# A change to a kernel

A Trainium2 kernel in raw Bass. Each change is traced through the code before it is run; then its result is given, and at the end why.

## The inputs

From the reference program:

~~~python
kernel_name = 'mk_prb_d4_jaxref_r8_6b454a'
~~~

The reference program's inputs, by name, type and shape:

~~~text
L0_attn_query: float32 [16, 256, 128]
L0_attn_Wq: float32 [128, 128]
L0_attn_bq: float32 [128]
L0_attn_Wk: float32 [128, 128]
L0_attn_bk: float32 [128]
L0_attn_Wv: float32 [128, 128]
L0_attn_bv: float32 [128]
L0_attn_Wo: float32 [128, 128]
L0_attn_bo: float32 [128]
L0_ffn_w12: float32 [8, 512, 128]
L0_ffn_w3: float32 [8, 128, 256]
L0_ffn_gate_w: float32 [8, 128]
L1_attn_u: float32 [128]
L1_attn_w: float32 [128]
L1_attn_tmk: float32 [128]
L1_attn_tmv: float32 [128]
L1_attn_tmr: float32 [128]
L1_attn_Wk: float32 [128, 128]
L1_attn_Wv: float32 [128, 128]
L1_attn_Wr: float32 [128, 128]
L1_attn_Wo: float32 [128, 128]
L1_attn_bo: float32 [128]
L1_ffn_gate_W: float32 [128, 8]
L1_ffn_gate_b: float32 [8]
L1_ffn_expert_W: float32 [8, 128, 128]
L1_ffn_expert_b: float32 [8, 128]
L2_attn_Wq: float32 [1024, 128]
L2_attn_Wk: float32 [1024, 128]
L2_attn_Wv: float32 [1024, 128]
L2_attn_Wa: float32 [1024, 128]
L2_attn_ba: float32 [1024]
L2_attn_Wb: float32 [16, 128]
L2_attn_bb: float32 [16]
L2_attn_Wg: float32 [16, 128]
L2_attn_bg: float32 [16]
L2_attn_WaR: float32 [1024, 128]
L2_attn_baR: float32 [1024]
L2_attn_Wo: float32 [128, 1024]
L2_attn_ln_w: float32 [128]
L2_attn_ln_b: float32 [128]
L2_ffn_n1_w: float32 [128]
L2_ffn_n2_w: float32 [128]
L2_ffn_wq: float32 [128, 128]
L2_ffn_wk: float32 [128, 128]
L2_ffn_wv: float32 [128, 128]
L2_ffn_wo: float32 [128, 128]
L2_ffn_qn_w: float32 [8]
L2_ffn_kn_w: float32 [8]
L2_ffn_gate_w: float32 [4, 128]
L2_ffn_e0_up: float32 [256, 128]
L2_ffn_e0_down: float32 [128, 256]
L2_ffn_e1_w1: float32 [256, 128]
L2_ffn_e1_w2: float32 [256, 128]
L2_ffn_e1_down: float32 [128, 256]
L2_ffn_e2_l1: float32 [256, 128]
L2_ffn_e2_l2: float32 [256, 256]
L2_ffn_e2_l3: float32 [256, 256]
L2_ffn_e2_l4: float32 [128, 256]
L2_ffn_e3_down: float32 [128, 128]
L2_ffn_e3_up: float32 [256, 128]
L2_ffn_e3_out: float32 [128, 256]
L3_attn_Wq: float32 [128, 1024]
L3_attn_Wk: float32 [128, 1024]
L3_attn_Wv: float32 [128, 1024]
L3_attn_Wf: float32 [128, 1024]
L3_attn_Wb: float32 [128, 16]
L3_attn_A_log: float32 [16]
L3_attn_dt_bias: float32 [1024]
L3_attn_Wg: float32 [128, 1024]
L3_attn_bg: float32 [1024]
L3_attn_Wo: float32 [1024, 128]
L3_attn_norm_w: float32 [64]
L3_ffn_Wqkv: float32 [6, 128, 3072]
L3_ffn_q_scale: float32 [6, 64]
L3_ffn_k_scale: float32 [6, 64]
L3_ffn_Wo: float32 [6, 1024, 128]
L3_ffn_ln_g: float32 [6, 128]
L3_ffn_ln_b: float32 [6, 128]
L3_ffn_W1: float32 [6, 128, 682]
L3_ffn_b1: float32 [6, 682]
L3_ffn_W2: float32 [6, 341, 128]
L3_ffn_b2: float32 [6, 128]
~~~

## The kernel

This version passes the check below. Parts that the changes do not touch are left out, as marked.

~~~python
from contextlib import ExitStack
import concourse.bass as bass
from concourse import mybir
import numpy as np
F32 = mybir.dt.float32
U32 = mybir.dt.uint32
ALU = mybir.AluOpType
ACT = mybir.ActivationFunctionType
AX = mybir.AxisListType.X
P = 128
B, T, D = 16, 256, 128
N = B * T
BLK = 512
NBLK = N // BLK
TILES = N // P
HEADS = 16
NEG = -1.0e30
HD = 64
INNER = HEADS * HD
PAIRS = HEADS // 2
class Stage:
# ... lines 22 to 30 left out
                def _(sp):
                    for s in self.sems:
                        self.nc.sync.sem_clear(s)
        return self.ctx.__exit__(*e)
    def sb(self, name, shape, dt=F32):
        return self.ctx.enter_context(self.nc.sbuf_tensor(f"{self.name}_{name}", shape, dt))
    def ps(self, name, shape, dt=F32):
        return self.ctx.enter_context(self.nc.psum_tensor(f"{self.name}_{name}", shape, dt))
    def sem(self, name):
        s = self.ctx.enter_context(self.nc.semaphore(f"{self.name}_{name}"))
        self.sems.append(s)
        return s
class Chain:
    def __init__(self, eng, sem, per_turn=0, turn=0):
        self.eng, self.sem, self.per_turn, self.turn, self.n = eng, sem, per_turn, turn, 0
    def link(self, ins):
        ins.then_inc(self.sem, 1)
        self.n += 1
# ... lines 49 to 54 stand in the diff
    return ap.to_broadcast(shape)
class Pack:
    def __init__(self):
        self.at, self.n, self.rows = {}, 0, {}
    def add(self, name, rows, cols):
        self.at[name] = (self.n, rows, cols)
        self.n += cols
    def of(self, tile, name):
        a, rows, cols = self.at[name]
# ... lines 64 to 66 left out
    for name, rows, cols in pieces:
        p.add(name, rows, cols)
    return p
def load_pack(nc, st, dram, tile, name):
    landed = st.sem(name + "_landed")
    with nc.Block() as blk:
        @blk.sync
        def _(sp):
            sp.dma_start(tile[:], dram).then_inc(landed, 16)
            sp.wait_ge(landed, 16)
def layer_norm(nc, name, src, dst, mean_w, eps_col, gain=None, shift=None):
    with Stage(nc, name) as st:
        sq = st.sb("sq", [P, N])
        mean_ps = st.ps("mean", [P, 2, BLK])
        var_ps = st.ps("var", [P, 2, BLK])
        std = st.sb("std", [P, 2, BLK])
        mean_ready, centered, squared = st.sem("mean_ready"), st.sem("centered"), st.sem("squared")
# ... lines 84 to 86 left out
        with nc.Block() as blk:
# ... lines 88 to 101 left out
            def _(dve):
# ... lines 103 to 109 left out
                with dve.Fori(0, NBLK // 2) as i:
                    c = Chain(dve, dve_step, 2 + 2 * extra, i)
                    for k in range(2):
                        dve.wait_ge(std_ready, 2 * i + k + 3)
                        c.link(nc.vector.reciprocal(std[:, k, :], std[:, k, :]))
                        cols = dst[:, block(2 * i + k)]
# ... lines 116 to 122 left out
            def _(act):
# ... lines 124 to 129 left out
                with act.Fori(0, NBLK // 2) as i:
                    for k in range(2):
                        act.wait_ge(var_ready, 2 * i + k + 1)
                        act.wait_ge(normed, 2 * i + k + 1)
                        nc.scalar.activation(std[:, k, :], var_ps[:, k, :], ACT.Sqrt,
                                             bias=eps_col).then_inc(std_ready, 1)
# ... lines 136 to 138 left out
    W = lambda n: L0.of(w, n)
# ... lines 140 to 142 left out
        neg, pos = st.sb("neg", [P, 2, D]), st.sb("pos", [P, 2, D])
# ... lines 144 to 152 left out
        numden_ready, ctx_ready, o_ready, added, dve_step = (
            st.sem(n) for n in ("numden_ready", "ctx_ready", "o_ready", "added", "dve_step"))
# ... lines 155 to 159 left out
                    nc.tensor.matmul(q_ps[:], W("wq"), xb[:], start=True, stop=True)
# ... lines 161 to 174 left out
            def _(act):
                with act.Fori(0, B) as b:
                    act.wait_ge(added, b + 1)
                    nc.scalar.activation(xb[:], g.xn[:, bass.ds(b * T, T)], ACT.Copy).then_inc(xb_ready, 1)
                    act.wait_ge(min_ready, b + 1)
                    nc.scalar.activation(qpos[:], q_ps[:], ACT.Relu, bias=W("bq"))
                    nc.scalar.activation(pos[:], kv_ps[:, :, 0:D], ACT.Relu)
                    nc.scalar.activation(kv[:, :, D:2 * D], kv_ps[:, :, D:2 * D], ACT.Copy)
                    nc.scalar.activation(qneg[:], qneg[:], ACT.Exp)
                    nc.scalar.activation(neg[:], neg[:], ACT.Exp).then_inc(exp_ready, 1)
# ... lines 185 to 213 left out
    before = g.c("before%d" % E).rearrange("p (a e) -> p a e", a=1).to_broadcast([P, TILES, E * E])
# ... lines 215 to 249 left out
            def _(act):
                act.wait_ge(exp_in, 1)
                nc.scalar.activation(s[:], s[:], ACT.Exp).then_inc(exp_out, 1)
            @blk.vector
            def _(dve):
                c = Chain(dve, dve_step)
                c.link(nc.vector.memset(prob_t[:], 0.0))
                dve.wait_ge(scores_ready, 1)
                weigh(dve, c, s_ps, s, mask, prob, t_gt, t_eq, rank, one, exp_in, exp_out)
                nc.vector.sem_inc(prob_ready, 1)
                for half in range(2):
                    dve.wait_ge(turned, half + 1)
                    nc.vector.tensor_copy(prob_t[0:E, half * 2048:(half + 1) * 2048].rearrange("p (a n) -> p a n", a=4),
                                          p_ps[:]).then_inc(moved, 1)
# ... lines 264 to 299 left out
                            nc.tensor.matmul(pr_ps[:, e % 2, :], g.c("pick8").rearrange("k (e m) -> k e m", e=8)[:, e, :],
                                             prob_t[:, block(i)], start=True, stop=True)
# ... lines 302 to 313 left out
            def _(act):
                with act.Fori(0, NBLK) as i:
                    for u in range(UNITS):
                        act.wait_ge(up_ready, i * UNITS + u + 1)
                        act.wait_ge(hid_ready, i * UNITS + u + 1)
                        nc.scalar.activation(sil[:, u % 2, :], h_ps[:, u % 2, 0, :], ACT.Silu).then_inc(silu_ready, 1)
# ... lines 320 to 339 left out
    W = lambda n: L1.of(w, n)
    with Stage(nc, "l1a") as st:
        xs, om = st.sb("xs", [P, T]), st.sb("om", [P, 3])
# ... lines 343 to 352 left out
            def _(pe):
                with pe.Fori(0, B) as i:
                    pe.wait_ge(mixed, i + 1)
                    pe.wait_ge(sig_done, i + 1)
                    for n, wn in enumerate(("wk", "wv", "wr")):
                        mm = nc.tensor.matmul(kvr_ps[:, n, 0:T], W(wn), mixs[:, n, :] if n == 2 else mix[:, n, :],
                                              start=True, stop=True)
                    mm.then_inc(kvr_ready, 1)
                    pe.wait_ge(wr_ready, i + 1)
                    nc.tensor.matmul(o_ps[:], W("wo"), wr[:], start=True, stop=True).then_inc(o_ready, 1)
            @blk.scalar
            def _(act):
                with act.Fori(0, B) as i:
                    act.wait_ge(mixed, i + 1)
                    nc.scalar.activation(mixs[:, 2, :], mix[:, 2, :], ACT.Sigmoid).then_inc(sig_done, 1)
                    act.wait_ge(args_ready, i + 1)
                    nc.scalar.activation(e1[:], e1x[:], ACT.Exp)
                    nc.scalar.activation(e2[:], e2x[:], ACT.Exp).then_inc(exps_ready, 1)
# ... lines 371 to 422 left out
def linear_experts(nc, g, w, prob_t):
    EW = L1.of(w, "ew").rearrange("p (e n) -> p e n", e=8)
    with Stage(nc, "l1f") as st:
# ... lines 426 to 429 left out
        with nc.Block() as blk:
# ... lines 431 to 437 left out
                        nc.tensor.matmul(pr_ps[:, e % 2, :], g.c("pick8").rearrange("k (e m) -> k e m", e=8)[:, e, :], pb,
                                         start=True, stop=True).then_inc(comb_ready, 1)
# ... lines 440 to 448 left out
            def _(dve):
                nc.vector.sem_inc(scaled, 2)
                nc.vector.sem_inc(out_used, 1)
                with dve.Fori(0, NBLK) as i:
# ... lines 453 to 460 left out
                    nc.vector.sem_inc(out_used, 1)
                    c.close()
L2A = layout([("wk", P, INNER), ("wq", P, INNER), ("wv", P, INNER), ("wa", P, INNER), ("war", P, INNER),
              ("wbg", P, 2 * HEADS), ("wo", P, PAIRS * D), ("lnw", P, 1), ("lnb", P, 1),
              ("ba", P, INNER), ("bbg", P, 2 * HEADS),
              ("cum", P, P), ("ends", P, 8), ("keep", P, 4 * P), ("keep_r", P, 3 * P)])
CH = 32
# ... lines 468 to 493 stand in the diff
        O = at(8)
        v = st.sb("v", [P, INNER])
        km, kmr = st.sb("km", [P, INNER]), st.sb("kmr", [P, INNER])
        TS = st.sb("TS", [P, PAIRS, 3, P])
        TR = st.sb("TR", [P, PAIRS, 2, P])
        KS, KR = st.sb("KS", [P, PAIRS, 2, P]), st.sb("KR", [P, PAIRS, 2, P])
# ... lines 500 to 516 stand in the diff
                 "o_flipped", "ot_ready", "y_ready", "added", "dve_step", "zeroed", "pe_go", "dve_go")
        S = {n: st.sem(n) for n in names}
# ... lines 519 to 536 stand in the diff
                pe.wait_ge(S["flip_used"], 7 * t + n + 1)
# ... lines 538 to 570 stand in the diff
                    pe.wait_ge(S["y_added"], 32 * t + 8 * p_)
                    pe.wait_ge(S["nl_moved"], 32 * t + 8 * p_)
# ... lines 573 to 583 left out
                for l in range(5):
                    for wv in range(2):
# ... lines 586 to 592 left out
                        for ch in range(4):
                            Nm, Lm = NL[:, wv, 0, ch, :], NL[:, wv, 1, ch, :]
                            cols = slice(ch * P, (ch + 1) * P)
# ... lines 596 to 609 left out
            def whole(bank0, h, lhs, rhs, stop):
                f, par = divmod(h, 2)
                return nc.tensor.matmul(big[:, bank0 + par, f * HD:(f + 1) * HD], lhs, rhs[:, h * HD:(h + 1) * HD], start=False, stop=stop)
            def solve(chain0, out):
# ... lines 614 to 616 left out
                                          start=True, stop=True)
# ... lines 618 to 629 stand in the diff
                by_batch(4, h, TS, 2, SS, "open")
                mm = whole(4, h, A[:, h, 1, :], U, True)
            mm.then_inc(S["s3"], 1)
# ... lines 633 to 640 stand in the diff
                by_batch(4, h, TS, 1, SS, "open")
# ... lines 642 to 645 left out
            def update(k_, u_, out):
                for h in range(HEADS):
                    f, par = divmod(h, 2)
                    for b in range(GB):
                        rows, cols = slice(32 * b, 32 * b + 32), slice(h * HD, (h + 1) * HD)
                        mm = nc.tensor.matmul(big[par * HD:(par + 1) * HD, b, f * HD:(f + 1) * HD], k_[rows, cols], u_[rows, cols],
# ... lines 652 to 654 left out
            pe.wait_ge(S["s_added"], t + 1)
# ... lines 656 to 661 stand in the diff
            pe.wait_ge(S["ot_ready"], t + 1)
# ... lines 663 to 690 stand in the diff
                for n, dst in enumerate(dsts):
                    act.wait_ge(S["flipped"], 7 * t + n0 + n + 1)
                    turned = big[:, 4:6, :].rearrange("p c (f n) -> p (c f) n", n=P)
                    if dst is KS or dst is KR:
                        nc.scalar.activation(dst[0:HD, :, 0, :], turned[0:HD], ACT.Copy)
                        nc.scalar.activation(dst[HD:P, :, 1, :], turned[HD:P], ACT.Copy).then_inc(S["flip_used"], 1)
                    else:
                        nc.scalar.activation(dst, turned, ACT.Copy).then_inc(S["flip_used"], 1)
# ... lines 699 to 702 left out
            for p_ in range(PAIRS // 2):
                for l in range(4):
                    for wv in range(2):
# ... lines 706 to 708 left out
                        if l < 3:
                            src, dst = big[:, 3 * wv:3 * wv + 2, :], NL[:, wv].rearrange("p m c n -> p m (c n)")
# ... lines 711 to 720 stand in the diff
            ins.then_inc(S["o_ready"], 1)
            act.wait_ge(S["o_flipped"], t + 1)
            nc.scalar.activation(OT, big[:, 6:8, :].rearrange("p c (f n) -> p (c f) n", n=P), ACT.Copy).then_inc(S["ot_ready"], 1)
        def pool_tile(pool, t):
            pool.wait_ge(S["kn_ready"], t + 1)
            for s, (k_, wait_flip) in enumerate(((km, None), (kmr, 7 * t + 4))):
                pool.wait_ge(S["e_ready"], 2 * t + s + 1)
                nc.gpsimd.tensor_tensor(k_[:], kn, em, ALU.mult).then_inc(S["pool_made"], 1)
# ... lines 729 to 765 stand in the diff
            nc.vector.tensor_tensor(heads(X), heads(v[:]), by_head(bgm[:, 0, :]), ALU.mult)
            for p_ in range(PAIRS // 2):
                for wv in range(2):
                    f = 2 * p_ + wv
                    dve.wait_ge(S["mats_ready"], 8 * t + f + 1)
                    nc.vector.sem_inc(S["dve_go"], 1)
                    for par in range(2):
# ... lines 773 to 778 left out
                        ins = nc.vector.copy_predicated(AR[:, h, :], keep_r[:, 1, :], b[:, 1, :])
                    ins.then_inc(S["masked"], 1)
                    dve.wait_ge(S["masked"], 8 * t + f + 1)
                    nc.vector.tensor_tensor(Y[:, f], NL[:, wv, 0], g.c("ident").unsqueeze(1).to_broadcast([P, 4, P]), ALU.add).then_inc(S["y_start"], 1)
                for l in range(1, 5):
                    for wv in range(2):
                        f = 2 * p_ + wv
                        dve.wait_ge(S["lev_ready"], 40 * t + 10 * p_ + 2 * l + wv + 1)
                        yf = Y[:, f].rearrange("p c n -> p (c n)")
# ... lines 788 to 845 stand in the diff
              ("e3a", P, P), ("e3b", P, 2 * P), ("e3d", P, 2 * D)])
QUADS = HEADS // 4
def rms_norm(nc, name, src, dst, mean_w, eps_col, weight):
    with Stage(nc, name) as st:
        sq, root = st.sb("sq", [P, 2, BLK]), st.sb("root", [P, 2, BLK])
        ms_ps = st.ps("ms", [P, 2, BLK])
        squared, ms_ready, root_ready, normed, step = (st.sem(n) for n in ("squared", "ms_ready", "root_ready", "normed", "step"))
        with nc.Block() as blk:
            @blk.tensor
            def _(pe):
                with pe.Fori(0, NBLK // 2) as i:
                    for k in range(2):
                        pe.wait_ge(squared, 2 * i + k + 1)
                        pe.wait_ge(root_ready, 2 * i + k + 1)
                        nc.tensor.matmul(ms_ps[:, k, :], mean_w, sq[:, k, :], start=True, stop=True).then_inc(ms_ready, 1)
            @blk.scalar
            def _(act):
                nc.scalar.sem_inc(root_ready, 2)
                with act.Fori(0, NBLK // 2) as i:
                    for k in range(2):
                        nc.scalar.activation(sq[:, k, :], src[:, block(2 * i + k)], ACT.Square).then_inc(squared, 1)
                    for k in range(2):
                        act.wait_ge(ms_ready, 2 * i + k + 1)
                        act.wait_ge(normed, 2 * i + k + 1)
                        nc.scalar.activation(root[:, k, :], ms_ps[:, k, :], ACT.Sqrt, bias=eps_col).then_inc(root_ready, 1)
            @blk.vector
            def _(dve):
                nc.vector.sem_inc(normed, 2)
                with dve.Fori(0, NBLK // 2) as i:
                    c = Chain(dve, step, 2, i)
                    for k in range(2):
                        dve.wait_ge(root_ready, 2 * i + k + 3)
                        c.link(nc.vector.reciprocal(root[:, k, :], root[:, k, :]))
                        nc.vector.scalar_tensor_tensor(out=dst[:, block(2 * i + k)], in0=src[:, block(2 * i + k)], scalar=weight,
                                                       in1=root[:, k, :], op0=ALU.mult, op1=ALU.mult).then_inc(normed, 1)
                    c.close()
def causal_attention(nc, g, w, h):
    W = lambda n: L2F.of(w, n)
    with Stage(nc, "l2h") as st:
        hb = st.sb("hb", [P, T])
        raw = st.sb("raw", [P, 2, 2 * T])
        sq, root = st.sb("sq", [P, 2, 2 * T]), st.sb("root", [P, 2, 2 * T])
# ... lines 888 to 895 left out
        big = st.ps("big", [P, 8, BLK])
# ... lines 897 to 899 left out
        S = {n: st.sem(n) for n in names}
# ... lines 901 to 907 left out
                        mm = nc.tensor.matmul(big[:, 7, t * P:(t + 1) * P], hb[:, t * P:(t + 1) * P], W("wv"), start=True, stop=True)
# ... lines 909 to 992 left out
                nc.vector.sem_inc(S["added"], 1)
# ... lines 994 to 1030 left out
                    nc.vector.sem_inc(S["added"], 1)
# ... lines 1032 to 1050 left out
def mixed_experts(nc, g, w, xf, prob_t):
    W = lambda n: L2F.of(w, n)
    part = lambda n, k: W(n)[:, k * P:(k + 1) * P]
    CHUNKS = [
# ... lines 1055 to 1062 left out
    at = {c[0]: n for n, c in enumerate(CHUNKS)}
    OUTS = [n for n, c in enumerate(CHUNKS) if c[3]]
    NC, NO = len(CHUNKS), len(OUTS)
    RING = 4
    with Stage(nc, "l2m") as st:
        hid = st.sb("hid", [P, NC, BLK])
        big = st.ps("big", [P, 8, BLK])
        up_ready, hid_ready, scaled, used, spread, out_used, step = (
            st.sem(n) for n in ("up_ready", "hid_ready", "scaled", "used", "spread", "out_used", "step"))
        with nc.Block() as blk:
            @blk.tensor
            def _(pe):
                with pe.Fori(0, NBLK) as i:
# ... lines 1076 to 1093 left out
                            nc.tensor.matmul(big[:, 6 + e % 2, :], g.c("pick8").rearrange("k (e m) -> k e m", e=8)[:, expert, :],
                                             prob_t[:, block(i)], start=True, stop=True).then_inc(spread, 1)
                    def down(m):
                        wn, k = CHUNKS[OUTS[m]][3]
# ... lines 1098 to 1111 left out
            def _(act):
                nc.scalar.sem_inc(hid_ready, RING)
                with act.Fori(0, NBLK) as i:
                    for n, (name, products, expert, out) in enumerate(CHUNKS):
                        act.wait_ge(up_ready, NC * i + n + 1)
                        if n == 0:
                            act.wait_ge(out_used, i + 1)
                        nc.scalar.activation(hid[:, n, :], big[:, n % RING, :], ACT.Silu if expert == 1 else ACT.Gelu).then_inc(hid_ready, 1)
            @blk.vector
            def _(dve):
                nc.vector.sem_inc(out_used, 1)
                with dve.Fori(0, NBLK) as i:
                    c = Chain(dve, step, 2 + 1 + 1, i)
                    xs = g.x[:, block(i)]
# ... lines 1126 to 1133 left out
                    for r in range(32, P, 32):
                        xr = g.x[r:r + 32, block(i)]
                        ins = nc.vector.tensor_tensor(xr, xr, big[r:r + 32, 5, :], ALU.add)
                    c.link(ins)
                    nc.vector.sem_inc(out_used, 1)
# ... lines 1139 to 1142 left out
L3A = layout([("wq", P, INNER), ("wk", P, INNER), ("wv", P, INNER), ("wf", P, INNER), ("wg", P, INNER),
              ("wb", P, HEADS), ("wo", P, PAIRS * D), ("dt", P, PAIRS), ("bg", P, PAIRS), ("a_log", P, HEADS),
              ("norm_w", P, 1)])
# ... lines 1146 to 1154 stand in the diff
    with Stage(nc, "l3a") as st:
        dmask = st.sb("dmask", [P, HEADS, T])
# ... lines 1157 to 1167 left out
        big = st.ps("big", [P, 8, BLK])
# ... lines 1169 to 1173 left out
        S = {n: st.sem(n) for n in names}
# ... lines 1175 to 1200 left out
                nc.tensor.matmul(big[:, c, :], xb[:, par, t * P:(t + 1) * P], W("wv")[:, c * BLK:(c + 1) * BLK],
                                 start=True, stop=True).then_inc(S["v_ready"], 1)
# ... lines 1203 to 1299 left out
        def act_turn(act, a, par, last=False):
# ... lines 1301 to 1351 left out
            nc.vector.tensor_tensor(xs, xs, big[:, 7, 0:T], ALU.add).then_inc(S["added"], 1)
# ... lines 1353 to 1439 left out
            def _(pool):
                pool_v(pool, 0)
                pool_turn(pool, 0, first=True)
                pool_turn(pool, 1)
                with pool.Fori(2, B - 1) as a:
                    pool_turn(pool, a)
                pool_turn(pool, B - 1, last=True)
                for f in range(PAIRS):
                    pool_units(pool, B, f, slice(2, 3))
                    pool_final(pool, B - 1, f)
# ... lines 1450 to 1460 left out
                    ins = nc.vector.tensor_tensor(dmask[:, h, :], dmask[:, h, :], g.c("earlier"), ALU.mult)
# ... lines 1462 to 1480 left out
QN = 96
def window_attention(nc, g, w, layer):
    W = lambda n: L3W.of(w, n)
# ... lines 1484 to 1492 left out
        ss, rn, unit = (st.sb(n, [P, 2, 2, T]) for n in ("ss", "rn", "unit"))
# ... lines 1494 to 1500 left out
        big = st.ps("big", [P, 8, BLK])
# ... lines 1502 to 1505 left out
        S = {n: st.sem(n) for n in names}
# ... lines 1507 to 1526 left out
            nc.tensor.matmul(big[:, c, :], xb[:, par, KT[t]:KT[t] + P], W("wv")[:, c * BLK:(c + 1) * BLK],
                             start=True, stop=True).then_inc(S["v_ready"], 1)
# ... lines 1529 to 1637 left out
        def act_turn_of(act, a, par, last=False):
# ... lines 1639 to 1688 left out
            nc.vector.tensor_tensor(ys, ys, big[:, 7, 0:T], ALU.add).then_inc(S["added"], 1)
# ... lines 1690 to 1718 left out
                nc.gpsimd.tensor_tensor(ks[:, f % 4, :], rot[:, f % 2, 1, 0, :], rot[:, f % 2, 1, 1, :], ALU.add).then_inc(S["summed"], 1)
# ... lines 1720 to 1748 left out
            def _(pool):
                pool_sums(pool, 0, 0)
                pool_sums(pool, 1, 1)
                with pool.Fori(0, (B - 2) // 2) as i:
                    pool_sums(pool, 2 * i + 2, 0)
                    pool_sums(pool, 2 * i + 3, 1)
# ... lines 1755 to 1777 left out
    W = lambda n: L3F.of(w, n)
# ... lines 1779 to 1781 left out
        xs = st.sb("xs", [P, N])
# ... lines 1783 to 1785 left out
            def _(dve):
                shift_copy(nc.vector, xs[:], y[:], shifted)
# ... lines 1788 to 1815 left out
            def _(act):
                with act.Fori(0, NBLK) as i:
                    for c in range(3):
                        act.wait_ge(up_ready, 3 * i + c + 1)
                        act.wait_ge(hid_ready, 3 * i + c + 1)
                        r = ROWS[c]
                        nc.scalar.activation(ge[0:r, c, :], h_ps[0:r, c, 1, :], ACT.Gelu,
                                             bias=W("b1")[0:r, 3 + c:4 + c]).then_inc(gelu_ready, 1)
# ... lines 1824 to 1848 left out
    pick8 = np.zeros((P, 8, P), np.float32)
# ... lines 1850 to 1885 left out
        g.xn = ctx.enter_context(nc.sbuf_tensor("xn", [P, N], F32))
        const = ctx.enter_context(nc.sbuf_tensor("const", [P, CONST.n], F32))
        g.c = lambda n: CONST.of(const, n) if n in CONST.at else CONST3.of(g.const3, n)
        g.ones_row = CONST.of(const, "ones_row")[:, 0:P]
# ... lines 1890 to 1892 left out
            def _(sp):
                sp.dma_start(g.x[:], dram["x"]).then_inc(in_landed, 16)
                sp.dma_start(const[:], dram["const"]).then_inc(in_landed, 16)
                sp.wait_ge(in_landed, 32)
# ... lines 1897 to 1938 left out
                    wa, wf = st.sb("wa", [P, L3W.n]), st.sb("wf", [P, L3F.n])
# ... lines 1940 to 1948 left out
                        def _(dve):
                            nc.vector.tensor_tensor(g.x[:], g.x[:], g.xn[:], ALU.add).then_inc(done, 1)
# ... lines 1951 to 1953 left out
            def _(sp):
                sp.dma_start(out, g.x[:]).then_inc(stored, 16)
                sp.wait_ge(stored, 16)
# ... lines 1957 to 1960 left out
    for name, (at, rows, cols) in pack.at.items():
# ... lines 1962 to 1995 left out
    upto, before = same & (row_t <= col_t), same & (row_t < col_t)
    after = same & (row_t > col_t)
    first = same & (row_t < CH // 2)
    ends = np.stack([(b_[:, None] == np.arange(GB)) & (row_t < CH // 2), (b_[:, None] == np.arange(GB)) & (row_t >= CH // 2)], -1)
# ... lines 2000 to 2034 left out
        wq, wk, wv = np.split(i[a + "Wqkv"][l], 3, -1)
# ... lines 2036 to 2060 left out
~~~

## The check

Each version is built for the chip and then run in the instruction-level simulator with its race detector on. The run must end, and the outputs must be finite and agree with the reference within bounds. A version can fail by a data race, a semaphore race, a deadlock, NaN or inf, wrong values, a read of memory that it has not written, or a refusal by the build. The simulator fills memory that was never written with NaN and refuses most reads of bytes that still belong to an earlier tile.

## Change 1, to the kernel above

~~~diff
--- before.py
+++ after.py
@@ -49,6 +49,9 @@
         self.eng.wait_ge(self.sem, self.turn * self.per_turn + self.n)
     def close(self):
         assert self.n == self.per_turn, (self.n, self.per_turn)
+def wait_for(eng, sem, count):
+    if not isinstance(count, int) or count > 0:
+        eng.wait_ge(sem, count)
 def block(i):
     return bass.ds(i * BLK, BLK)
 def bcast(ap, shape):
@@ -468,26 +471,38 @@
 GB = P // CH
 NG, NCH = B // GB, T // CH
 def delta_attention(nc, g, dram):
-    kept = nc.dram_tensor("xn_kept", (P, N), F32).ap()
+    kept, x_kept = (nc.dram_tensor(n, (P, N), F32).ap() for n in ("xn_kept", "x_kept"))
     I32 = mybir.dt.int32
     with Stage(nc, "l2d") as st:
         w = st.sb("w", [P, L2A.n])
         W = lambda n: L2A.of(w, n)
         load_pack(nc, st, dram["l2a"], w, "l2a")
-        saved = st.sem("saved")
+        saved, summed_up = st.sem("saved"), st.sem("summed_up")
         with nc.Block() as blk:
+            @blk.vector
+            def _(dve):
+                nc.vector.tensor_tensor(g.x[:], g.x[:], g.xn[:], ALU.add).then_inc(summed_up, 1)
             @blk.sync
             def _(sp):
                 sp.dma_start(kept, g.xn[:]).then_inc(saved, 16)
                 sp.wait_ge(saved, 16)
+                sp.wait_ge(summed_up, 1)
+                sp.dma_start(x_kept, g.x[:]).then_inc(saved, 16)
+                sp.wait_ge(saved, 32)
+        layer_norm(nc, "l2dn", g.xn, g.x, g.c("mean"), g.c("eps5"), W("lnw"), W("lnb"))
+        by_batch_of = lambda ap, gi: ap.rearrange("p (g b c t) -> p g b c t", g=NG, b=GB, t=CH)[:, gi]
+        by_tile_of = lambda ap, gi: ap.rearrange("p (g c b t) -> p g b c t", g=NG, b=GB, t=CH)[:, gi]
+        with nc.Block() as blk:
             @blk.vector
             def _(dve):
-                nc.vector.tensor_tensor(g.x[:], g.x[:], g.xn[:], ALU.add)
-        layer_norm(nc, "l2dn", g.xn, g.xn, g.c("mean"), g.c("eps5"), W("lnw"), W("lnb"))
+                for gi in range(NG):
+                    for bi in range(GB):
+                        nc.vector.tensor_copy(by_tile_of(g.xn[:], gi)[:, bi], by_batch_of(g.x[:], gi)[:, bi])
         xt = st.sb("xt", [P, P])
         arena = st.sb("arena", [P, 9 * INNER])
         at = lambda n: arena[:, n * INNER:(n + 1) * INNER]
-        kp, k0, qp, ez, sp_, ep, em, kn, q = (at(n) for n in range(9))
+        kp, k0, qp, ez, ep, em = (at(n) for n in (0, 1, 2, 3, 5, 6))
+        kn, q, sp_s, sp_r = (g.x[:, n * INNER:(n + 1) * INNER] for n in range(4))
         Y = arena[:, 0:4 * INNER].rearrange("p (f c n) -> p f c n", f=PAIRS, c=4)
         X, U, UR = at(4), at(5), at(6)
         OT = at(7).rearrange("p (f n) -> p f n", f=PAIRS)
@@ -500,17 +515,17 @@
         A, AR = st.sb("A", [P, HEADS, 2, P]), st.sb("AR", [P, HEADS, P])
         NL = st.sb("NL", [P, 2, 2, 4, P])
         SS, RR = st.sb("SS", [P, GB, PAIRS, HD]), st.sb("RR", [P, GB, PAIRS, HD])
-        bgm, neg = st.sb("bgm", [P, 2, HEADS]), st.sb("neg", [P, 2, HEADS])
+        bgm, neg, bgm_next = (st.sb(n, [P, 2, HEADS]) for n in ("bgm", "neg", "bgm_next"))
         ss = st.sb("ss", [P, HEADS])
         er = st.sb("er", [P, 2, PAIRS, GB, 2])
-        fac, last = st.sb("fac", [P, 2, GB, PAIRS]), st.sb("last", [P, 2, GB, PAIRS])
+        fac, last_ends = st.sb("fac", [P, 2, GB, PAIRS]), st.sb("last", [P, 2, GB, PAIRS])
         big = st.ps("big", [P, 8, BLK])
         wide = lambda a: big[:, a:a + 2, :].rearrange("p c n -> p (c n)")
         heads = lambda ap: ap.rearrange("p (h d) -> p h d", h=HEADS)
         by_head = lambda ap: ap.unsqueeze(2).to_broadcast([P, HEADS, HD])
         keep = W("keep").bitcast(I32).rearrange("p (m n) -> p m n", m=4)
         keep_r = W("keep_r").bitcast(I32).rearrange("p (m n) -> p m n", m=3)
-        names = ("xt_ready", "proj_ready", "act_used", "dve_used", "small_ready", "small_used", "squared", "summed", "root",
+        names = ("xt_ready", "early_ready", "early_used", "early_step", "proj_ready", "act_used", "dve_used", "squared", "summed", "root",
                  "kn_ready", "exp_done", "ln_ready", "e_ready", "ends_ready", "ends_used", "dve_made", "pool_made", "flipped", "flip_used",
                  "mats_ready", "masked", "y_start", "lev_ready", "nl_moved", "y_added", "scaled", "s1", "x_ready", "s2", "u_ready",
                  "s3", "r_ready", "s4", "xr_ready", "s5", "ur_ready", "s6", "o_ready", "s7", "s_added", "s8", "r_added",
@@ -519,18 +534,33 @@
         split = lambda ap: ap.rearrange("p (f q d) -> p q f d", q=2, d=HD)
         even_odd = lambda a: big[:, a:a + 2, :].rearrange("p q (f d) -> p q f d", d=HD)
         time = lambda tile_, gi, ci: tile_.rearrange("p (b t) -> p b t", t=T)[:, bass.ds(gi * GB, GB), bass.ds(ci * CH, CH)]
-        def tensor_tile(pe, t):
-            pe.wait_ge(S["xt_ready"], t + 1)
-            def wide_product(u, lhs, wn, bias=None):
+        def tensor_early(pe, t, n):
+            if n == 0:
+                wait_for(pe, S["xt_ready"], t + 1)
+            wait_for(pe, S["early_used"], 5 * t + n)
+            if n == 0:
+                nc.tensor.matmul(big[:, 6, 0:2 * HEADS], xt[:], W("wbg"), start=True, stop=False)
+                mm = nc.tensor.matmul(big[:, 6, 0:2 * HEADS], g.ones_row, W("bbg"), start=False, stop=True)
+            else:
+                wn, bias = ((W("wk"), None), (W("wq"), None), (W("wa"), 0), (W("war"), 1))[n - 1]
+                for c in range(2):
+                    cols = slice(c * BLK, (c + 1) * BLK)
+                    mm = nc.tensor.matmul(big[:, 6 + c, :], xt[:], wn[:, cols], start=True, stop=bias is None)
+                    if bias is not None:
+                        mm = nc.tensor.matmul(big[:, 6 + c, :], g.c("pick8")[:, bias * P:(bias + 1) * P], W("ba")[:, cols], start=False, stop=True)
+            mm.then_inc(S["early_ready"], 1)
+        def tensor_tile(pe, t, last=False):
+            def early(n):
+                if not last:
+                    tensor_early(pe, t + 1, n)
+            def wide_product(u, lhs, wn):
                 for c in range(2):
                     out, cols = big[:, 2 * (u % 2) + c, :], slice(c * BLK, (c + 1) * BLK)
-                    mm = nc.tensor.matmul(out, lhs, wn[:, cols], start=True, stop=bias is None)
-                    if bias is not None:
-                        mm = nc.tensor.matmul(out, g.c("pick8")[:, bias * P:(bias + 1) * P], W("ba")[:, cols], start=False, stop=True)
+                    mm = nc.tensor.matmul(out, lhs, wn[:, cols], start=True, stop=True)
                 mm.then_inc(S["proj_ready"], 1)
             def ends(s):
                 for f in range(PAIRS):
-                    mm = nc.tensor.matmul(big[:, 7, 64 * s + 8 * f:64 * s + 8 * f + 8], sp_[:, f * P:(f + 1) * P], W("ends"), start=True, stop=True)
+                    mm = nc.tensor.matmul(big[:, 7, 64 * s + 8 * f:64 * s + 8 * f + 8], (sp_s, sp_r)[s][:, f * P:(f + 1) * P], W("ends"), start=True, stop=True)
                 mm.then_inc(S["ends_ready"], 1)
             def flip(n, made, count, src):
                 pe.wait_ge(S[made], count)
@@ -538,33 +568,23 @@
                 for f in range(PAIRS):
                     mm = nc.tensor.transpose(big[:, 4 + f // 4, (f % 4) * P:(f % 4 + 1) * P], src[:, f * P:(f + 1) * P], g.c("ident"))
                 mm.then_inc(S["flipped"], 1)
-            wide_product(0, xt[:], W("wk"))
-            wide_product(1, xt[:], W("wq"))
-            nc.tensor.matmul(big[:, 6, 0:2 * HEADS], xt[:], W("wbg"), start=True, stop=False)
-            nc.tensor.matmul(big[:, 6, 0:2 * HEADS], g.ones_row, W("bbg"), start=False, stop=True).then_inc(S["small_ready"], 1)
-            pe.wait_ge(S["act_used"], 3 * t + 1)
-            wide_product(2, xt[:], W("wv"))
-            pe.wait_ge(S["act_used"], 3 * t + 2)
-            wide_product(3, xt[:], W("wa"), 0)
-            pe.wait_ge(S["act_used"], 3 * t + 3)
-            pe.wait_ge(S["ln_ready"], 2 * t + 1)
-            wide_product(4, W("cum"), sp_)
+            pe.wait_ge(S["added"], t + 1)
+            pe.wait_ge(S["xt_ready"], t + 1)
+            wide_product(0, xt[:], W("wv"))
+            pe.wait_ge(S["ln_ready"], 2 * t + 2)
+            wide_product(1, W("cum"), sp_s)
             ends(0)
-            pe.wait_ge(S["dve_used"], 4 * t + 1)
-            wide_product(5, xt[:], W("war"), 1)
+            ends(1)
+            pe.wait_ge(S["act_used"], t + 1)
+            wide_product(2, W("cum"), sp_r)
             flip(0, "dve_made", 3 * t + 1, k0)
             flip(1, "dve_made", 3 * t + 2, kp)
             flip(2, "pool_made", 4 * t + 1, km[:])
             flip(3, "pool_made", 4 * t + 2, qp)
-            pe.wait_ge(S["dve_used"], 4 * t + 2)
-            pe.wait_ge(S["ln_ready"], 2 * t + 2)
-            wide_product(6, W("cum"), sp_)
-            ends(1)
             flip(4, "dve_made", 3 * t + 3, kp)
             flip(5, "pool_made", 4 * t + 3, kmr[:])
             flip(6, "pool_made", 4 * t + 4, qp)
             pe.wait_ge(S["flip_used"], 7 * t + 8)
-            pe.wait_ge(S["small_used"], t + 1)
             pe.wait_ge(S["ends_used"], 2 * t + 2)
             for p_ in range(PAIRS // 2):
                 if p_:
@@ -618,12 +638,15 @@
                 mm.then_inc(S[out], 1)
             pe.wait_ge(S["y_added"], 32 * t + 32)
             pe.wait_ge(S["scaled"], t + 1)
+            early(0)
             nc.tensor.sem_inc(S["pe_go"], 1)
             for h in range(HEADS):
                 mm = by_batch(0, h, TS, 0, SS, "alone")
             mm.then_inc(S["s1"], 1)
+            early(1)
             pe.wait_ge(S["x_ready"], t + 1)
             solve(0, "s2")
+            early(2)
             pe.wait_ge(S["u_ready"], t + 1)
             nc.tensor.sem_inc(S["pe_go"], 1)
             for h in range(HEADS):
@@ -633,8 +656,10 @@
             for h in range(HEADS):
                 mm = by_batch(0, h, TR, 0, RR, "alone")
             mm.then_inc(S["s4"], 1)
+            early(3)
             pe.wait_ge(S["xr_ready"], t + 1)
             solve(2, "s5")
+            early(4)
             pe.wait_ge(S["ur_ready"], t + 1)
             nc.tensor.sem_inc(S["pe_go"], 1)
             for h in range(HEADS):
@@ -656,6 +681,8 @@
             nc.tensor.sem_inc(S["pe_go"], 1)
             update(kmr, UR, "s8")
             pe.wait_ge(S["o_ready"], t + 1)
+            if not last:
+                pe.wait_ge(S["early_used"], 5 * (t + 1) + 5)
             for f in range(PAIRS):
                 mm = nc.tensor.transpose(big[:, 6 + f // 4, (f % 4) * P:(f % 4 + 1) * P], O[:, f * P:(f + 1) * P], g.c("ident"))
             mm.then_inc(S["o_flipped"], 1)
@@ -663,28 +690,45 @@
             for f in range(PAIRS):
                 mm = nc.tensor.matmul(big[:, 6, 0:P], W("wo")[:, f * D:(f + 1) * D], OT[:, f, :], start=(f == 0), stop=(f == PAIRS - 1))
             mm.then_inc(S["y_ready"], 1)
-        def scalar_tile(act, t, gi, ci):
+        def scalar_early(act, t, part):
+            if part == 0:
+                wait_for(act, S["proj_ready"], 3 * t)
+                wait_for(act, S["dve_made"], 3 * t)
+                wait_for(act, S["pool_made"], 4 * t)
+                nc.scalar.activation(xt[:], g.xn[:, bass.ds(t * P, P)], ACT.Copy).then_inc(S["xt_ready"], 1)
+                wait_for(act, S["early_ready"], 5 * t + 1)
+                nc.scalar.activation(bgm_next[:].rearrange("p a h -> p (a h)"), big[:, 6, 0:2 * HEADS], ACT.Sigmoid).then_inc(S["early_used"], 1)
+                wait_for(act, S["early_ready"], 5 * t + 2)
+                nc.scalar.activation(kn, wide(6), ACT.Copy).then_inc(S["early_used"], 1)
+                wait_for(act, S["early_used"], 5 * t + 2)
+                nc.scalar.activation(q, kn, ACT.Square).then_inc(S["squared"], 1)
+            elif part == 1:
+                wait_for(act, S["summed"], t + 1)
+                nc.scalar.activation(ss[:], ss[:], ACT.Sqrt).then_inc(S["root"], 1)
+                wait_for(act, S["early_ready"], 5 * t + 3)
+                nc.scalar.activation(q, wide(6), ACT.Copy).then_inc(S["early_used"], 1)
+            elif part in (2, 3):
+                z = (sp_s, sp_r)[part - 2]
+                wait_for(act, S["early_used"], 5 * t + 2 + part)
+                nc.scalar.activation(z, z, ACT.Exp).then_inc(S["exp_done"], 1)
+            else:
+                for n, z in enumerate((sp_s, sp_r)):
+                    wait_for(act, S["exp_done"], 2 * t + n + 1)
+                    nc.scalar.activation(z, z, ACT.Ln, bias=1.0).then_inc(S["ln_ready"], 1)
+        def scalar_tile(act, t, last=False):
+            def early(part):
+                if not last:
+                    scalar_early(act, t + 1, part)
             act.wait_ge(S["added"], t + 1)
-            nc.scalar.activation(xt[:].rearrange("p (b t) -> p b t", t=CH), time(g.xn[:], gi, ci), ACT.Copy).then_inc(S["xt_ready"], 1)
-            for u, dst in enumerate((kn, q, v[:])):
-                act.wait_ge(S["proj_ready"], 7 * t + u + 1)
-                nc.scalar.activation(dst, wide(2 * (u % 2)), ACT.Copy).then_inc(S["act_used"], 1)
-                if u == 0:
-                    act.wait_ge(S["act_used"], 3 * t + 1)
-                    nc.scalar.activation(ep, kn, ACT.Square).then_inc(S["squared"], 1)
-                    act.wait_ge(S["summed"], t + 1)
-                    nc.scalar.activation(ss[:], ss[:], ACT.Sqrt).then_inc(S["root"], 1)
-                    act.wait_ge(S["small_ready"], t + 1)
-                    nc.scalar.activation(bgm[:].rearrange("p a h -> p (a h)"), big[:, 6, 0:2 * HEADS], ACT.Sigmoid).then_inc(S["small_used"], 1)
+            act.wait_ge(S["ln_ready"], 2 * t + 2)
+            nc.scalar.activation(ez, sp_s, ACT.Exp)
+            act.wait_ge(S["proj_ready"], 3 * t + 1)
+            nc.scalar.activation(v[:], wide(0), ACT.Copy).then_inc(S["act_used"], 1)
             def decays(s):
-                act.wait_ge(S["dve_used"], 4 * t + 2 * s + 1)
-                nc.scalar.activation(ez, ez, ACT.Exp).then_inc(S["exp_done"], 1)
-                act.wait_ge(S["exp_done"], 2 * t + s + 1)
-                nc.scalar.activation(sp_, ez, ACT.Ln, bias=1.0).then_inc(S["ln_ready"], 1)
-                act.wait_ge(S["dve_used"], 4 * t + 2 * s + 2)
+                act.wait_ge(S["dve_used"], 2 * t + s + 1)
                 nc.scalar.activation(em, ep, ACT.Exp, scale=-1.0)
                 nc.scalar.activation(ep, ep, ACT.Exp).then_inc(S["e_ready"], 1)
-                act.wait_ge(S["ends_ready"], 2 * t + s + 1)
+                act.wait_ge(S["ends_ready"], 2 * t + 2)
                 nc.scalar.activation(er[:, s].rearrange("p f b k -> p (f b k)"), big[:, 7, 64 * s:64 * s + 64], ACT.Exp,
                                      scale=-1.0).then_inc(S["ends_used"], 1)
             def flips(n0, dsts):
@@ -711,10 +755,15 @@
                         else:
                             src, dst = big[:, 3 * wv + 1, :], NL[:, wv, 1].rearrange("p c n -> p (c n)")
                         nc.scalar.activation(dst, src, ACT.Copy).then_inc(S["nl_moved"], 1)
+            early(0)
             act.wait_ge(S["s2"], t + 1)
             nc.scalar.activation(U, wide(2), ACT.Copy).then_inc(S["u_ready"], 1)
+            early(1)
+            early(2)
             act.wait_ge(S["s5"], t + 1)
             nc.scalar.activation(UR, wide(2), ACT.Copy).then_inc(S["ur_ready"], 1)
+            early(3)
+            early(4)
             act.wait_ge(S["s6"], t + 1)
             for par in range(2):
                 ins = nc.scalar.activation(split(O)[:, par], even_odd(4)[:, par], ACT.Copy)
@@ -729,37 +778,48 @@
                 if s == 1:
                     pool.wait_ge(S["flipped"], wait_flip)
                 nc.gpsimd.tensor_tensor(qp, q, ep, ALU.mult).then_inc(S["pool_made"], 1)
-        def vector_tile(dve, t, gi, ci):
+        def vector_early(dve, t, part):
+            if part == 0:
+                c = Chain(dve, S["early_step"], 3, t)
+                wait_for(dve, S["squared"], t + 1)
+                nc.vector.tensor_reduce(ss[:], heads(q), AX, ALU.add).then_inc(S["summed"], 1)
+                wait_for(dve, S["root"], t + 1)
+                c.link(nc.vector.tensor_scalar(ss[:], ss[:], 1e-12, None, ALU.max))
+                c.link(nc.vector.reciprocal(ss[:], ss[:]))
+                c.link(nc.vector.tensor_tensor(heads(kn), heads(kn), by_head(ss[:]), ALU.mult))
+                c.close()
+                nc.vector.sem_inc(S["kn_ready"], 1)
+            else:
+                wait_for(dve, S["early_ready"], 5 * t + 3 + part)
+                wait_for(dve, S["e_ready"], 2 * t)
+                wait_for(dve, S["ends_ready"], 2 * t)
+                nc.vector.tensor_scalar((sp_s, sp_r)[part - 1], wide(6), -1.0, 40.0, ALU.mult, ALU.min).then_inc(S["early_used"], 1)
+        def vector_tile(dve, t, last=False):
+            def early(part):
+                if not last:
+                    vector_early(dve, t + 1, part)
             c = Chain(dve, S["dve_step"], LINKS, t)
-            dve.wait_ge(S["squared"], t + 1)
-            nc.vector.tensor_reduce(ss[:], heads(ep), AX, ALU.add).then_inc(S["summed"], 1)
-            dve.wait_ge(S["root"], t + 1)
-            c.link(nc.vector.tensor_scalar(ss[:], ss[:], 1e-12, None, ALU.max))
-            c.link(nc.vector.reciprocal(ss[:], ss[:]))
-            c.link(nc.vector.tensor_tensor(heads(kn), heads(kn), by_head(ss[:]), ALU.mult))
-            nc.vector.sem_inc(S["kn_ready"], 1)
-            dve.wait_ge(S["small_used"], t + 1)
+            dve.wait_ge(S["early_used"], 5 * t + 1)
+            c.link(nc.vector.tensor_copy(bgm[:], bgm_next[:]))
             c.link(nc.vector.tensor_scalar(neg[:], bgm[:], -1.0, None, ALU.mult))
             for s in range(2):
-                dve.wait_ge(S["proj_ready"], 7 * t + 4 + 2 * s)
-                nc.vector.tensor_scalar(ez, wide(2), -1.0, 40.0, ALU.mult, ALU.min).then_inc(S["dve_used"], 1)
-                dve.wait_ge(S["proj_ready"], 7 * t + 5 + 2 * s)
+                dve.wait_ge(S["proj_ready"], 3 * t + 2 + s)
                 if s == 1:
                     dve.wait_ge(S["pool_made"], 4 * t + 2)
-                nc.vector.tensor_scalar(ep, wide(0), 80.0, -80.0, ALU.min, ALU.max).then_inc(S["dve_used"], 1)
+                nc.vector.tensor_scalar(ep, wide(2 - 2 * s), 80.0, -80.0, ALU.min, ALU.max).then_inc(S["dve_used"], 1)
                 dve.wait_ge(S["e_ready"], 2 * t + s + 1)
                 if s == 1:
                     dve.wait_ge(S["flipped"], 7 * t + 2)
                 c.link(nc.vector.tensor_tensor(kp, kn, ep, ALU.mult))
                 if s == 0:
-                    nc.vector.scalar_tensor_tensor(out=k0, in0=ez, scalar=1.0, in1=kp, op0=ALU.add, op1=ALU.mult).then_inc(S["dve_made"], 1)
+                    nc.vector.tensor_tensor(k0, ez, kp, ALU.mult).then_inc(S["dve_made"], 1)
                     dve.wait_ge(S["dve_made"], 3 * t + 1)
                 nc.vector.tensor_tensor(heads(kp), heads(kp), by_head(neg[:, s, :]), ALU.mult).then_inc(S["dve_made"], 1)
             dve.wait_ge(S["ends_used"], 2 * t + 2)
             for s, state in enumerate((SS, RR)):
                 er_b = er[:, s].rearrange("p f b k -> p b f k")
-                c.link(nc.vector.tensor_tensor(fac[:, s], last[:, s], er_b[:, :, :, 0], ALU.mult))
-                c.link(nc.vector.tensor_copy(last[:, s], er_b[:, :, :, 1]))
+                c.link(nc.vector.tensor_tensor(fac[:, s], last_ends[:, s], er_b[:, :, :, 0], ALU.mult))
+                c.link(nc.vector.tensor_copy(last_ends[:, s], er_b[:, :, :, 1]))
                 flat = state[:].rearrange("p b f d -> p (b f) d")
                 ins = nc.vector.tensor_tensor(flat, flat, fac[:, s].rearrange("p b f -> p (b f)").unsqueeze(2).to_broadcast([P, 32, HD]), ALU.mult)
             ins.then_inc(S["scaled"], 1)
@@ -788,58 +848,82 @@
                         nc.vector.tensor_tensor(yf, yf, big[:, 3 * wv + 2, :], ALU.add).then_inc(S["y_added"], 1)
             dve.wait_ge(S["s1"], t + 1)
             nc.vector.tensor_tensor(split(X), split(X), even_odd(0), ALU.add).then_inc(S["x_ready"], 1)
+            early(0)
             dve.wait_ge(S["s3"], t + 1)
             c.link(nc.vector.tensor_tensor(split(X), split(v[:]), even_odd(4), ALU.subtract))
             c.link(nc.vector.tensor_scalar(X, X, 1.0, -1.0, ALU.min, ALU.max))
             c.link(nc.vector.tensor_tensor(heads(X), heads(X), by_head(bgm[:, 1, :]), ALU.mult))
             dve.wait_ge(S["s4"], t + 1)
             nc.vector.tensor_tensor(split(X), split(X), even_odd(0), ALU.add).then_inc(S["xr_ready"], 1)
+            early(1)
+            early(2)
             for state, ready, done in ((SS, "s7", "s_added"), (RR, "s8", "r_added")):
                 dve.wait_ge(S[ready], t + 1)
                 flat = state[:].rearrange("p b f d -> p (b f d)")
                 nc.vector.tensor_tensor(flat, flat, big[:, 0:4, :].rearrange("p c n -> p (c n)"), ALU.add).then_inc(S[done], 1)
             dve.wait_ge(S["y_ready"], t + 1)
-            xs = time(g.x[:], gi, ci)
-            c.link(nc.vector.tensor_tensor(xs, xs, big[:, 6, 0:P].rearrange("p (b t) -> p b t", t=CH), ALU.add))
+            c.link(nc.vector.tensor_copy(g.xn[:, bass.ds(t * P, P)], big[:, 6, 0:P]))
             nc.vector.sem_inc(S["added"], 1)
             c.close()
-        LINKS = 4 + 2 + 4 + 3 + 1
+        LINKS = 2 + 2 + 4 + 3 + 1
         with nc.Block() as blk:
             @blk.tensor
             def _(pe):
                 pe.wait_ge(S["zeroed"], 1)
-                with pe.Fori(0, NG) as gi:
-                    with pe.Fori(0, NCH) as ci:
-                        tensor_tile(pe, gi * NCH + ci)
+                for n in range(5):
+                    tensor_early(pe, 0, n)
+                with pe.Fori(0, NG * NCH - 1) as t:
+                    tensor_tile(pe, t)
+                tensor_tile(pe, NG * NCH - 1, last=True)
             @blk.scalar
             def _(act):
                 nc.scalar.sem_inc(S["flip_used"], 1)
-                with act.Fori(0, NG) as gi:
-                    with act.Fori(0, NCH) as ci:
-                        scalar_tile(act, gi * NCH + ci, gi, ci)
+                for part in range(5):
+                    scalar_early(act, 0, part)
+                with act.Fori(0, NG * NCH - 1) as t:
+                    scalar_tile(act, t)
+                scalar_tile(act, NG * NCH - 1, last=True)
             @blk.gpsimd
             def _(pool):
-                with pool.Fori(0, NG) as gi:
-                    with pool.Fori(0, NCH) as ci:
-                        pool_tile(pool, gi * NCH + ci)
+                with pool.Fori(0, NG * NCH) as t:
+                    pool_tile(pool, t)
             @blk.vector
             def _(dve):
                 for buf in (A, AR, NL, KS, KR):
                     ins = nc.vector.memset(buf[:], 0.0)
                 nc.vector.sem_inc(S["added"], 1)
                 ins.then_inc(S["zeroed"], 1)
-                with dve.Fori(0, NG) as gi:
+                for part in range(3):
+                    vector_early(dve, 0, part)
+                def start_states():
                     nc.vector.memset(SS[:], 0.0)
                     nc.vector.memset(RR[:], 0.0)
-                    nc.vector.memset(last[:], 1.0)
+                    nc.vector.memset(last_ends[:], 1.0)
+                with dve.Fori(0, NG - 1) as gi:
+                    start_states()
                     with dve.Fori(0, NCH) as ci:
-                        vector_tile(dve, gi * NCH + ci, gi, ci)
-        back = st.sem("back")
+                        vector_tile(dve, gi * NCH + ci)
+                start_states()
+                with dve.Fori((NG - 1) * NCH, NG * NCH - 1) as t:
+                    vector_tile(dve, t)
+                vector_tile(dve, NG * NCH - 1, last=True)
+        back, results_added = st.sem("back"), st.sem("results_added")
         with nc.Block() as blk:
             @blk.sync
             def _(sp):
+                sp.dma_start(g.x[:], x_kept).then_inc(back, 16)
+                sp.wait_ge(back, 16)
+                sp.wait_ge(results_added, 1)
                 sp.dma_start(g.xn[:], kept).then_inc(back, 16)
-                sp.wait_ge(back, 16)
+                sp.wait_ge(back, 32)
+            @blk.vector
+            def _(dve):
+                dve.wait_ge(back, 16)
+                for gi in range(NG):
+                    for bi in range(GB):
+                        x_b = by_batch_of(g.x[:], gi)[:, bi]
+                        ins = nc.vector.tensor_tensor(x_b, x_b, by_tile_of(g.xn[:], gi)[:, bi], ALU.add)
+                ins.then_inc(results_added, 1)
 L2F = layout([("n1", P, 1), ("n2", P, 1), ("wq", P, 4 * P), ("wk", P, 4 * P), ("wv", P, D), ("qn", P, 1), ("kn", P, 1),
               ("wo", P, 4 * D), ("gate", P, 4), ("e0u", P, 2 * P), ("e0d", P, 2 * D), ("e1a", P, 2 * P), ("e1b", P, 2 * P),
               ("e1d", P, 2 * D), ("e2a", P, 2 * P), ("e2b", P, 4 * P), ("e2c", P, 4 * P), ("e2d", P, 2 * D),
@@ -1146,9 +1230,6 @@
 L3W = layout([("wq", P, INNER), ("wqr", P, INNER), ("wk", P, INNER), ("wkr", P, INNER), ("wv", P, INNER),
               ("wo", P, PAIRS * D), ("qs", P, 2), ("ks", P, 2)])
 L3F = layout([("w1", P, 6 * P), ("b1", P, 6), ("w2", P, 3 * D), ("b2", P, 1), ("g", P, 1), ("b", P, 1)])
-def wait_for(eng, sem, count):
-    if not isinstance(count, int) or count > 0:
-        eng.wait_ge(sem, count)
 def decay_attention(nc, g, w):
     W = lambda n: L3A.of(w, n)
     PARTS = (0, 1, 4, 8)
~~~

### Trace

1. Hunks in order.
 - `wait_for` moves up, unchanged.
 - `x_kept` and `summed_up` are added; layer norm now goes `g.xn` to `g.x`, then 16 copies permute `g.x` into `g.xn`.
 - `kn, q, sp_s, sp_r` become views of `g.x`; `bgm_next` is added and `last` is renamed `last_ends`.
 - `tensor_early`, `scalar_early` and `vector_early` use banks 6 and 7, `early_ready`, `early_used`, `early_step`.
 - `tensor_tile` keeps three wide products. The waits on `small_used` and `dve_used` go, and an `early_used` wait precedes the output transposes.
 - DVE link counts change and results go to `g.xn`.
 - The loops peel the last tile; the closing block restores `g.x`, adds the results and restores `g.xn`.

2. Opening block. DVE writes `g.x` and raises `summed_up`; SP waits for 1 before storing `x_kept`, then `sp.wait_ge(saved, 32)`. The other DMA reads only `g.xn`. The layer norm in the next stage may therefore overwrite `g.x`.

3. Permutation. N = 4·8·4·32 = 4096. Source `(g b c t)` and target `(g c b t)` both reduce to [P, c=8, t=32] after `[:, gi][:, bi]`. Columns t·128 to t·128+127 then hold tile t = 8·gi+ci in (b, t) order, the order the old `time` view gave. The four views in `g.x` end at 4·1024 = 4096, in bounds.

4. Does `early_used` count mixed engines ambiguously? Per tile: bgm (ACT) 1, kn (ACT) 2, q (ACT) 3, sp_s (DVE) 4, sp_r (DVE) 5. PE issues product n only after `5 * t + n`, and each consumer waits for its own `early_ready` (5t+1 to 5t+5). Increment n+1 thus always follows increment n. For t=0 the waits at 0 are skipped as ints; for tile 31 the base is 155 and the end 160.

5. Can the interleave deadlock? Middle tile t, preparing t+1.
 - ACT `early(0)` needs `proj_ready` 3(t+1), `dve_made` 3(t+1), `pool_made` 4(t+1), all already needed for the flips.
 - PE `early(0)` gets `xt_ready`; `early(1)` gets the bgm read, before ACT's `s2` wait.
 - DVE `early(0)` comes after `x_ready`, which needs only s1. ACT's `summed` wait follows U, so U is released first.
 - PE `early(3)` needs q, made in ACT `early(1)`, which needs PE `early(2)`, issued after s2.
 - ACT `early(2)` waits for the sp_s write: DVE `early(1)`, after `xr_ready`, with PE `early(3)` already issued. Nothing ACT owes is needed for s4 or `xr_ready`.
 - ACT then takes s5 and gives `ur_ready`; PE `early(4)` follows s5, DVE `early(2)` precedes its s7 wait, and ACT parts 3 and 4 precede s6.
 No cycle appears. In the prologue the three engines follow the same order, with PE first waiting for `zeroed`.

6. Bank 6 and 7 reuse. Does `ends` in bank 7 hit an unread early product? PE waits `ln_ready` 2t+2, and both Ln follow the sp_r read (early_used 5t+5). The removed `small_used` wait is covered by the same chain. Early product 0 of t+1 follows `y_added` 32t+32, and DVE's mask reads of that tile come earlier on DVE. The `o_flipped` transposes wait `5 * (t + 1) + 5`; the bank 6 result is read by DVE before `added`, which PE awaits at the next tile. The mask matmuls' banks are left out, but this ordering covers any bank.

7. Banks 0 to 3. Product 0 goes to banks 0 and 1, and ACT copies v. Product 1 goes to 2 and 3, and DVE reads `wide(2)`. Product 2 waits `act_used` t+1 and writes 0 and 1; DVE reads `wide(2 - 2 * s)` = `wide(0)`. `proj_ready` 3t+2+s matches. The lost `dve_used` wait is replaced: flip 4 waits `dve_made` 3t+3, after both reads.

8. SBUF reuse in `g.x`. kn for t+1 is written after `dve_made` and `pool_made`, so DVE and GpSimd have read the old kn. q as square scratch follows `pool_made`; the real q follows `summed`, so the reduce has finished. GpSimd's read of q follows `e_ready`, a later ACT instruction than the q copy; the Trainium skill's tensor engine page states that ScalarE's queue is strict FIFO. `sp_s` and `sp_r` are overwritten after `e_ready` 2(t+1) and `ends_ready` 2(t+1). Does the sp_r cumulative product escape those? `e_ready`'s second count follows `dve_used` 2t+2, which follows `proj_ready` 3t+3, so it does not.

9. Arena. ez is slice 3, inside Y. ACT writes it after `added` t+1, when all reads of Y have finished. ep and em (5, 6) overlay U and UR: DVE writes ep after its own s7 and s8 waits, ACT writes em after `dve_used`. X (4), OT (7) and O (8) now have no cross-tile tenant. `bgm_next` is rewritten only after `dve_made` 3(t+1), later than the linked copy to `bgm`.

10. Same-engine reads after writes. kn copy then Square has the wait 5t+2. Exp then Ln has `exp_done` 2t+n+1. Ln then ez Exp has `ln_ready`. ss and kn pass through `early_step`: three links, `Chain(..., 3, t)` agrees. `dve_step`: 2 (bgm, neg) + 2 kp + 4 factors + 3 X + 1 result = 12 = LINKS.

11. Values. Formerly k0 = (e+1)·kp with e = exp(min(−z, 40)). Now sp_s = ln(1+e), ez = exp(sp_s) = 1+e, at most about 2.4e17; k0 = ez·kp. Finite and equal up to rounding. sp_r is handled likewise.

12. Loops. PE and ACT run 0 to 30 then 31; DVE runs 3·8, then 24 to 30, then 31, with states reset at 0, 8, 16, 24; GpSimd runs 32. The `last` argument no longer hides a buffer. Growth in SBUF is one [P, 2, 16] tile; beside it come `x_kept` in DRAM and a few semaphores.

13. Closing. DVE waits `back` 16 before adding; the second DMA starts only after `results_added`, so 16 has one source, and `g.xn` is reloaded after its last read. The inverse views match step 3.

14. Weighing: no open fault remains. The riskiest new access is DVE overwriting sp_r while the cumulative product might still read it; `wait_for(dve, S["e_ready"], 2 * t)` closes it. The forecast is a pass, with residual risk in the omitted lines.

Verdict before the run: it passes the check (chance of passing: 84 in 100).

### Result

The version passed the check.

## Why change 1 passed

A near version failed with a data race:

~~~text
PsumBankConflict: PSUM bank conflict (core 0): Activation READ(l2d_big) and the earlier PE WRITE(l2d_big) both use PSUM bank 7, partitions 0-31, and nothing orders them: the earlier instruction is PE instruction #1066 and engine Activation is only synchronized with PE instructions through #1058.
Prior Instruction I-2452 :  PE Matmult out=[dt.float32@l2d_big_set+3704:[[4096, 128], [1, 8]]] in=[dt.float32@l2d_w_set+7362:[[8266, 128], [1, 8]], dt.float32@x_set+3968:[[4096, 128], [1, 128]]] start_tensor_calc=True stop_tensor_calc=True tile_size=(128, 128) tile_position=(0, 0)  update:S[l2d_ends_ready]++1
[cut]
~~~

From that version to this one:

~~~diff
--- before.py
+++ after.py
@@ -729,5 +729,5 @@
                 nc.scalar.activation(em, ep, ACT.Exp, scale=-1.0)
                 nc.scalar.activation(ep, ep, ACT.Exp).then_inc(S["e_ready"], 1)
-                act.wait_ge(S["ends_ready"], 2 * t + s + 1)
+                act.wait_ge(S["ends_ready"], 2 * t + 2)
                 nc.scalar.activation(er[:, s].rearrange("p f b k -> p (f b k)"), big[:, 7, 64 * s:64 * s + 64], ACT.Exp,
                                      scale=-1.0).then_inc(S["ends_used"], 1)
~~~

The easiest break is bank 7. The change puts `ends(0)` and `ends(1)` back to back on the tensor engine, writing columns 0–63 and 64–127 of `big[:, 7]`, while ScalarE reads that bank in `decays(0)`. The guard is `act.wait_ge(S["ends_ready"], 2 * t + 2)`: both groups have finished before either read.

The near version waited for `2 * t + s + 1`, so the s = 0 read needed only `ends(0)`. Its message fits: out offset 3704 = 7·512 + 64 + 8·7, and x_set+3968 = 3072 + 7·128, so the prior matmul is the last of `ends(1)`. ScalarE was synchronized through #1058, eight instructions before #1066, the length of one `ends` group. The disjoint columns do not help.

The rule is the Trainium skill's PSUM page: two engines must not access one bank and 32-partition quadrant at once, at any address. The message reports that nothing orders the two accesses, so nothing keeps them from breaching it.

The old kernel had the weaker wait, but `ends(1)` stood behind `pe.wait_ge(S["ln_ready"], 2 * t + 2)`, whose Ln in `decays(1)` follows the s = 0 read on ScalarE's strict FIFO queue. Now `ln_ready` is raised by the early part, before that tile's `decays`, so that wait no longer gives this order. The near version on a chip: not run.

The trace in hindsight. The forecast was right. Steps 4 to 8 carried it: the counts of `early_used`, the interleave and the reuse of banks and of `g.x`. The omission is in step 6, which tested bank 7 against early products but not `ends(1)` writing against ScalarE reading the `ends(0)` half; ScalarE's wait that closes this, `act.wait_ge(S["ends_ready"], 2 * t + 2)`, appears in no step; the `ends_ready` 2(t+1) of step 8 is VectorE's wait before it overwrites `sp_s` and `sp_r`. Step 14 accordingly named another access as the riskiest. Step 6 could not see the banks of the mask matmuls, which are in left-out lines, and argued for any bank. The pass settles, for the simulator, that doubt, the deadlock question and the residual risk in omitted lines.

To carry over. When a change moves two producer groups for one PSUM bank next to each other, check that a reader of the first group waits for the last group too, even where the columns are disjoint, and whether the wait that used to separate them still implies that order.
